# A change to a kernel

A Trainium2 kernel in raw Bass. Each change is traced through the code before it is run; then its result is given, and at the end why.

## The inputs

The reference program's inputs, by name, type and shape:

~~~text
L0_attn_a_x: float32 [8, 256, 128]
L0_attn_a_in_proj_w: float32 [512, 128]
L0_attn_a_in_proj_b: float32 [512]
L0_attn_a_conv_w: float32 [256, 1, 4]
L0_attn_a_conv_b: float32 [256]
L0_attn_a_x_proj_w: float32 [40, 256]
L0_attn_a_dt_proj_w: float32 [256, 8]
L0_attn_a_dt_proj_b: float32 [256]
L0_attn_a_A_log: float32 [256, 16]
L0_attn_a_D_param: float32 [256]
L0_attn_a_out_proj_w: float32 [128, 256]
L0_attn_a_out_proj_b: float32 [128]
L0_attn_b_W: float32 [384, 128]
L0_attn_b_b: float32 [384]
L0_ffn_w_qr: float32 [4, 128]
L0_ffn_w_kvr: float32 [4, 128]
L0_ffn_w_q: float32 [4, 512, 128]
L0_ffn_w_kv: float32 [4, 1024, 128]
L0_ffn_w_out: float32 [4, 128, 512]
L0_ffn_null_kv: float32 [2, 4, 8, 1, 64]
L0_ffn_null_token: float32 [1, 1, 128]
L1_attn_a_W_qk: float32 [128, 128]
L1_attn_a_W_v: float32 [128, 128]
L1_attn_a_alibi_slope: float32 [1]
L1_attn_b_w_attn: float32 [384, 128]
L1_attn_b_w_proj: float32 [128, 128]
L1_ffn_W_r: float32 [128, 128]
L1_ffn_W_k: float32 [128, 128]
L1_ffn_W_v: float32 [128, 128]
L1_ffn_mu_r: float32 [128]
L1_ffn_mu_k: float32 [128]
L2_attn_a_Wq: float32 [128, 128]
L2_attn_a_bq: float32 [128]
L2_attn_a_Wk: float32 [128, 128]
L2_attn_a_bk: float32 [128]
L2_attn_a_Wv: float32 [128, 128]
L2_attn_a_bv: float32 [128]
L2_attn_a_Wo: float32 [128, 128]
L2_attn_a_bo: float32 [128]
L2_attn_a_R: float32 [8, 8]
L2_attn_b_Wq: float32 [128, 128]
L2_attn_b_bq: float32 [128]
L2_attn_b_Wk: float32 [128, 128]
L2_attn_b_bk: float32 [128]
L2_ffn_router_w: float32 [128, 8]
L2_ffn_router_b: float32 [8]
L2_ffn_w1: float32 [8, 128, 512]
L2_ffn_b1: float32 [8, 512]
L2_ffn_w2: float32 [8, 512, 128]
L2_ffn_b2: float32 [8, 128]
L2_ffn_ow1: float32 [128, 512]
L2_ffn_ob1: float32 [512]
L2_ffn_ow2: float32 [512, 128]
L2_ffn_ob2: float32 [128]
L3_attn_a_Wq: float32 [1024, 128]
L3_attn_a_bq: float32 [1024]
L3_attn_a_Wk: float32 [1024, 128]
L3_attn_a_bk: float32 [1024]
L3_attn_a_Wv: float32 [1024, 128]
L3_attn_a_bv: float32 [1024]
L3_attn_a_Wo: float32 [128, 1024]
L3_attn_a_bo: float32 [128]
L3_attn_b_Wq: float32 [128, 128]
L3_attn_b_Wk: float32 [128, 128]
L3_attn_b_Wv: float32 [128, 128]
L3_attn_b_Wo: float32 [128, 128]
L3_ffn_in_proj_w: float32 [4, 384, 128]
L3_ffn_in_proj_b: float32 [4, 384]
L3_ffn_out_proj_w: float32 [4, 128, 128]
L3_ffn_out_proj_b: float32 [4, 128]
L3_ffn_ln1_w: float32 [4, 128]
L3_ffn_ln1_b: float32 [4, 128]
L3_ffn_lin1_w: float32 [4, 512, 128]
L3_ffn_lin1_b: float32 [4, 512]
L3_ffn_lin2_w: float32 [4, 128, 512]
L3_ffn_lin2_b: float32 [4, 128]
L3_ffn_ln2_w: float32 [4, 128]
L3_ffn_ln2_b: float32 [4, 128]
L3_ffn_gate_w: float32 [4, 128]
L3_ffn_gate_b: float32 [4]
~~~

## The kernel

This version passes the check below. Parts that the changes do not touch are left out, as marked.

~~~python
from contextlib import ExitStack
import concourse.bass as bass
import numpy as np
from concourse import mybir
F32 = mybir.dt.float32
BF16 = mybir.dt.bfloat16
ALU = mybir.AluOpType
ACT = mybir.ActivationFunctionType
AX_X = mybir.AxisListType.X
P = 128
B, T, D = 8, 256, 128
TT = T // P
NT = B * TT
# ... lines 14 to 20 left out
    def __init__(self, nc, name):
        self.nc, self.name, self.stack, self.sems = nc, name, ExitStack(), []
    def sb(self, name, shape, dt=F32):
        return self.stack.enter_context(self.nc.sbuf_tensor(f"{self.name}_{name}", shape, dt))
    def ps(self, name, shape, dt=F32):
        return self.stack.enter_context(self.nc.psum_tensor(f"{self.name}_{name}", shape, dt))
    def sem(self, name):
        s = self.nc.alloc_semaphore(f"{self.name}_{name}")
        self.sems.append(s)
        return s
# ... lines 31 to 37 left out
class Steps:
    def __init__(self, eng, sem):
        self.eng, self.sem, self.n = eng, sem, 0
    def mark(self, ins):
        self.n += 1
        ins.then_inc(self.sem, 1)
# ... lines 44 to 48 left out
    def restart(self):
# ... lines 50 to 56 stand in the diff
        veps = st.sb("veps", [P, NT])
        rstd = st.sb("rstd", [P, NT])
        hTp = st.ps("hTp", [P, 4, 512])
        stats_done, aggr_done, veps_done = st.sem("stats"), st.sem("aggr"), st.sem("veps")
        rstd_done, h_done, turned = st.sem("rstd"), st.sem("h"), st.sem("turned")
        loaded = st.sem("loaded")
        with nc.Block() as block:
            if big is not None:
                which, iota = big
                @block.sync
                def _(sp):
# ... lines 68 to 70 left out
                    sp.dma_start(g.BIG[:, half:width], g.a[which][:, half:width]).then_inc(loaded, 16)
# ... lines 72 to 87 stand in the diff
            def _(pool):
# ... lines 89 to 97 stand in the diff
                        .then_inc(rstd_done, 1)
# ... lines 99 to 105 stand in the diff
            def _(act):
# ... lines 107 to 110 left out
    def __init__(self):
        self.at, self.n, self.parts = {}, 0, []
# ... lines 113 to 125 left out
class SlotPlan:
    H, HD, HP, NC = 16, 8, 4, 4
# ... lines 128 to 130 left out
    def __init__(self, units, early, late, extra, mask=None, first=(), maxima=True):
        self.units, self.U, self.mask = units, units * self.NC, mask
        self.lag = 1 if mask is None else 2
        self.steps = range(-1, self.U + extra)
        self.tables = early, late
        self.keys, self.queries, self.masked = self.KEYS[mask], self.QUERIES[mask], self.MASKED.get(mask)
        self.n = [hi - lo for lo, hi in self.queries]
        self.width = sum(self.n)
        self.first = list(first) + [("qk", 0), ("v", 0)]
        order = self.first[:]
        for u in self.steps:
            order += self.early(u)
            if maxima and u + 1 < self.U:
                order.append(("m", u + 1))
            order += self.late(u)
        self.number = {item: n for n, item in enumerate(order)}
# ... lines 147 to 162 left out
        return self.pair(4 * u + 4, p)
# ... lines 164 to 169 stand in the diff
    def __init__(self, st):
        self.zeroed = st.sem("zeroed")
        self.v_zeroed = st.sem("v_zeroed")
        self.qk_first = [st.sem(f"qk_first{c}") for c in range(4)]
        self.cut = st.sem("cut")
        self.x_mm = st.sem("x_mm")
        self.x_used = st.sem("x_used")
        self.stored = st.sem("stored")
        self.qk_in = st.sem("qk_in")
        self.scored = st.sem("scored")
        self.maxed = st.sem("maxed")
        self.st_mm = st.sem("st_mm")
        self.expd = st.sem("expd")
        self.masked = st.sem("masked")
        self.pv = st.sem("pv")
        self.oc_cp = st.sem("oc_cp")
        self.turned = st.sem("turned")
        self.recip = st.sem("recip")
# ... lines 188 to 228 stand in the diff
class SlotBuffers:
    def __init__(self, st, a):
        self.qk = st.sb("qk", [P, 2, 2, a.NC, T])
        self.pk = st.sb("pk", [P, 2, 2, T])
        self.qA = st.sb("qA", [P, 2, T])
        self.v = st.sb("v", [P, 2, TT, a.H, 32])
        self.negm = st.sb("negm", [P, 2, TT, P])
        self.sT = st.sb("sT", [P, a.lag + 1, a.HP, TT * a.n[0]])
        self.oc = st.sb("oc", [P, 2, T])
        self.rden = st.sb("rden", [P, 2, TT, a.HP])
        self.o = st.sb("o", [P, 2, TT, D])
        self.oT = st.sb("oT", [P, T])
        self.R = st.ps("R", [P, 6, 512])
        self.X = st.ps("X", [P, 512])
        self.OB = st.ps("OB", [P, 512])
        self.sems = SlotSems(st)
def slot_setup_pool(pool, a, b):
    pool.memset(b.negm[:], 0.0).then_inc(b.sems.zeroed, 1)
    pool.memset(b.qk[:, 1, 0, :, :], 0.0).then_inc(b.sems.zeroed, 1)
# ... lines 248 to 314 left out
def slot_scores_pe(pe, g, a, b, u):
# ... lines 316 to 322 left out
    S = [b.R[:, a.scores_at(u, h // 2), :][:, h % 2, :] for h in range(a.HP)]
# ... lines 324 to 411 left out
        ins = pool.affine_select(out=m[:, :, 0:P], in_=m[:, :, 0:P], compare_op=ALU.is_ge, fill=0.0, base=0,
                                 pattern=[[0, 2 * TT], [1, P]], channel_multiplier=-1)
# ... lines 414 to 421 left out
def slot_max_dve(dve, a, b, u, p):
    s = b.sems
    dve.wait_ge(s.scored, 2 * u + p + 1)
    S = b.R[:, a.scores_at(u, p), :]
    at = slice(64 * p + a.HD, 64 * p + a.HD + 33, 32)
    if a.mask is None:
        ins = dve.tensor_reduce(b.negm[:, u % 2, :, at].rearrange("p t h -> p h t"),
                                S.rearrange("p h (t k) -> p h t k", t=TT), AX_X, ALU.max, negate=True)
# ... lines 430 to 440 left out
def slot_norm_dve(dve, a, b, j):
# ... lines 442 to 447 left out
    dve.tensor_tensor(b.o[:, r % 2, :, 32 * c:32 * (c + 1)].rearrange("p t (h e) -> p t h e", h=a.HP),
# ... lines 449 to 467 stand in the diff
        with nc.Block() as block:
            @block.sync
            def _(sp):
                for r in range(B):
# ... lines 472 to 491 stand in the diff
# ... lines 492 to 519 left out
            def _(act):
# ... lines 521 to 536 left out
                for u in a.steps:
# ... lines 538 to 544 left out
                    for item in a.late(u):
# ... lines 546 to 556 stand in the diff
# ... lines 557 to 568 left out
                    if 0 <= j < U:
                        r, c = divmod(j, NC)
                        if c == 0 and r >= 2:
                            if project:
                                dve.wait_ge(s.x_mm, a.number[("t", r - 2)] + 1)
# ... lines 574 to 583 stand in the diff
                 "high_copied", "high_masked", "pv", "oc_cp", "turned", "den", "recip", "o_norm")
        (self.zeroed, self.v_zeroed, self.x_mm, self.x_used, self.bent, self.phi, self.stored, self.qk_in, self.scored,
         self.low_masked, self.high_copied, self.high_masked, self.pv, self.oc_cp, self.turned, self.den, self.recip,
         self.o_norm) = [st.sem(n) for n in names]
        self.qk_first = [st.sem(f"qk_first{c}") for c in range(4)]
class LinearBuffers:
    def __init__(self, st, a):
        self.qk = st.sb("qk", [P, 2, 2, a.NC, T])
        self.pk = st.sb("pk", [P, 2, 2 * T])
        self.ex = st.sb("ex", [P, 2 * T])
        self.v = st.sb("v", [P, 2, TT, a.H, 32])
        self.sT = st.sb("sT", [P, a.lag + 1, a.HP, TT * a.n[0]])
        self.oc = st.sb("oc", [P, 2, T])
        self.rden = st.sb("rden", [P, 2, TT, a.HP])
        self.o = st.sb("o", [P, 2, TT, D])
        self.oT = st.sb("oT", [P, T])
        self.S = st.ps("S", [P, a.HP, 512])
        self.X = st.ps("X", [P, 512])
# ... lines 602 to 608 stand in the diff
    U, NC, HP = a.U, a.NC, a.HP
    scratch = nc.dram_tensor(f"{name}_scratch", (2, P, 2 * T), F32).ap()
# ... lines 611 to 617 stand in the diff
            return t[:, 2 * p:2 * p + 2, :].rearrange("p h (k q) -> p (h k) q", k=TT)[:, :, 0:P]
        with nc.Block() as block:
            @block.sync
            def _(sp):
                for r in range(B):
# ... lines 623 to 636 left out
                    if r >= 2:
                        sp.wait_ge(s.scored, 2 * NC * (r - 1))
                    of = scratch[r % 2].rearrange("(c h e) (n t) -> h e n c t", c=NC, h=HP, n=2)
                    for h in range(HP):
# ... lines 641 to 657 stand in the diff
# ... lines 658 to 759 left out
            def _(dve):
# ... lines 761 to 773 left out
                def norm(j):
# ... lines 775 to 783 left out
                    dve.tensor_tensor(b.o[:, r % 2, :, 32 * c:32 * (c + 1)].rearrange("p t (h e) -> p t h e", h=HP),
# ... lines 785 to 795 stand in the diff
                    for what, r in a.early(u):
                        if what == "y":
                            dve.wait_ge(s.x_mm, a.number[("y", r)] + 1)
                            xb = g.x[:, TT * r:TT * r + TT, :]
                            dve.tensor_tensor(xb, xb, b.X[:, 0:T].rearrange("p (t d) -> p t d", t=TT), ALU.add)\
                               .then_inc(s.x_used, 1)
                    if 0 <= u < U:
                        mask_low(u)
                    if 0 <= u - a.lag < U:
                        norm(u - a.lag)
# ... lines 806 to 816 stand in the diff
    a = SlotPlan(UNITS, early, late, 14)
    U, NC = a.U, a.NC
    scale = a.HD ** -0.5
    scratch = nc.dram_tensor(f"{name}_scratch", (2, P, 2 * T), F32).ap()
    with Stage(nc, name) as st:
# ... lines 822 to 829 left out
# ... lines 830 to 836 stand in the diff
# ... lines 837 to 845 left out
        stats = st.sb("stats", [P, 2, TT, 6])
        mv = st.sb("mv", [P, 2, TT, 2])
        veps = st.sb("veps", [P, 2, TT])
        rstd = st.sb("rstd", [P, 2, TT])
# ... lines 850 to 870 left out
        def at_step(u, c, rel):
            r = u // NC + rel
            return r if u % NC == c and 0 <= r < UNITS else None
        with nc.Block() as block:
            @block.sync
            def _(sp):
# ... lines 877 to 890 left out
                for r in range(UNITS):
# ... lines 892 to 896 left out
                    if r + 2 < UNITS:
                        sp.wait_ge(s.x_mm, max(a.number[("v", r)], a.number[("qk", r)]) + 1)
                        sp.wait_ge(s.x_used, a.number[("qk", r)] + 1)
# ... lines 900 to 909 stand in the diff
                    pool.wait_ge(veps_done, count)
                    pool.tensor_tensor(rstd[:, n, :], veps[:, n, :], g.neg_half[:, 0:TT], ALU.pow)\
                        .then_inc(rstd_ready, 1)
                moments = 0
                scaled = 0
                for u in a.steps:
# ... lines 916 to 935 left out
                    if (r := at_step(u, 1, -3)) is not None:
# ... lines 937 to 939 left out
# ... lines 940 to 945 stand in the diff
# ... lines 946 to 1006 left out
            def _(act):
# ... lines 1008 to 1038 left out
                for u in a.steps:
# ... lines 1040 to 1046 left out
                    for item in a.late(u):
# ... lines 1048 to 1060 stand in the diff
                    of = masked if k else lg
# ... lines 1062 to 1100 left out
                for u in a.steps:
# ... lines 1102 to 1143 left out
                    if (r := at_step(u, 1, -3)) is not None:
                        dve.wait_ge(rstd_ready, powers)
# ... lines 1146 to 1148 left out
                        ins.then_inc(r2_norm, 1)
                    if (r := at_step(u, 2, -3)) is not None:
                        dve.wait_ge(r2_scaled, 2 * r + 2)
# ... lines 1152 to 1158 stand in the diff
    scale = HD ** -0.5
    FRONT, TURN, PV, PROJ = 2, 2, 3, 4
# ... lines 1161 to 1166 left out
    number = {item: n for n, item in enumerate(item for u in steps for item in fronts(u) + projected(u))}
    with Stage(nc, name) as st:
# ... lines 1169 to 1178 left out
        S = st.ps("S", [P, 2, 2, 512])
        PT = st.ps("PT", [P, 2, 512])
        O = st.ps("O", [P, 512])
        X = st.ps("X", [P, 512])
# ... lines 1183 to 1188 stand in the diff
            def _(pool):
                pool.tensor_tensor(g.x[:], g.x[:], g.w("L3a_bo").unsqueeze(1).to_broadcast([P, NT, D]), ALU.add)\
                    .then_inc(bo_added, 1)
                for u in range(U):
                    pool.wait_ge(recip, u + 1)
# ... lines 1194 to 1199 stand in the diff
                    n = number[item]
                    if n:
                        pe.wait_ge(x_used, n)
                for u in steps:
                    if 0 <= u < U:
                        pe.wait_ge(x_used, number[("qk", u)] + 1)
# ... lines 1206 to 1289 left out
            def _(dve):
                dve.wait_ge(bias, 1)
                for u in steps:
# ... lines 1293 to 1311 left out
                    for item in projected(u):
# ... lines 1313 to 1315 left out
                        dve.wait_ge(x_mm, number[item] + 1)
# ... lines 1317 to 1322 stand in the diff
        d = st.sb("d", [P, 2, C])
# ... lines 1324 to 1330 left out
        (mu_ready, diff, mixed_k, mixed_r, k_mm, relu, squared, r_mm, v_mm, sig, multiplied, added) = [
            st.sem(n) for n in ("mu_ready", "diff", "mixed_k", "mixed_r", "k_mm", "relu", "squared", "r_mm",
                                "v_mm", "sig", "multiplied", "added")]
# ... lines 1334 to 1396 left out
def kernel_attention_stage(nc, g, name):
    C = 512
    H, HD = 16, 8
    inv = HD ** -0.5
    with Stage(nc, name) as st:
# ... lines 1402 to 1422 left out
        with nc.Block() as block:
# ... lines 1424 to 1524 left out
            def _(dve):
# ... lines 1526 to 1548 left out
                for j in range(8 + 2):
# ... lines 1550 to 1552 left out
                    if n >= 0:
                        dve.wait_ge(y_mm, n + 1)
                        xb = g.x[:, TT * n:TT * n + TT, :]
                        dve.tensor_tensor(xb, xb, Y[:, 0:T].rearrange("p (t n) -> p t n", t=TT), ALU.add)\
                           .then_inc(y_add, 1)
# ... lines 1558 to 1564 stand in the diff
# ... lines 1565 to 1569 left out
    with Stage(nc, name) as st:
# ... lines 1571 to 1581 left out
        bufT = st.sb("bufT", [P, NS])
# ... lines 1583 to 1586 left out
# ... lines 1587 to 1593 stand in the diff
            HT = sr.ps("HT", [P, 4, C])
            loaded, turned, hT_cp, steps_done, logits, onehot_ready, counted = [
                sr.sem(n) for n in ("loaded", "h_turned", "hT_cp", "steps", "logits", "onehot", "counted")]
            with nc.Block() as block:
                @block.sync
                def _(sp):
# ... lines 1600 to 1605 left out
                    sp.wait_ge(cleared, 1)
                    sp.dma_start(sent.rearrange("(k p) d -> p k d", p=P), bufT[:].rearrange("p (k d) -> p k d", d=D))\
                      .then_inc(sent_zero, 16)
                    if big is not None:
# ... lines 1610 to 1619 stand in the diff
# ... lines 1620 to 1638 left out
                        act.activation(g.hT[:, r * T:(r + 1) * T], HT[:, r % 4, 0:T], ACT.Copy).then_inc(hT_cp, 1)
# ... lines 1640 to 1651 stand in the diff
                                             g.w("moe_rb").unsqueeze(1).to_broadcast([P, NT, E]), ALU.add))
# ... lines 1653 to 1675 left out
        with Stage(nc, name + "e") as se:
            H = se.ps("H", [P, 2, C])
# ... lines 1678 to 1856 left out
def alibi_attention_stage(nc, g, name):
    scale = D ** -0.5
    with Stage(nc, name) as st:
# ... lines 1860 to 1869 left out
        S = st.ps("S", [P, 2, 512])
# ... lines 1871 to 2295 left out
class RoutedPlan:
    G, NB = 4, 4
    UNITS = 4 * B
    GROUPS = UNITS // NB
    TAIL = 5
    def __init__(self):
        self.steps = []
        for i in range(self.UNITS + self.TAIL):
            items = []
            if i == 0:
                items += self.front(0, "gather") + self.front(0, "q") + self.front(0, "k")
            if i < self.UNITS:
                items.append(("v", i))
                nxt = i // self.NB + 1
                if nxt < self.GROUPS and i % self.NB:
                    items += self.front(nxt, ("gather", "q", "k")[i % self.NB - 1])
            if 0 <= i - 1 < self.UNITS:
                items.append(("turn", i - 1))
            self.steps.append(items)
        self.number = {item: n for n, item in enumerate(item for s in self.steps for item in s)}
# ... lines 2316 to 2318 left out
    def unit(self, i):
# ... lines 2320 to 2326 stand in the diff
    wq, wk, wv, wo = g.big("r_wq"), g.big("r_wk"), g.big("r_wv"), g.big("r_wo")
    with Stage(nc, name) as st:
        sig = st.sb("sig", [P, TT, B, 2 * G])
        slot = st.sb("slot", [P, TT, B, 2 * G])
        rcount = st.sb("rcount", [P, TT, B])
# ... lines 2332 to 2338 stand in the diff
            best = sr.sb("best", [ROWS, 8])
            mask_kv = sr.sb("mask_kv", [ROWS, T])
            mask = sr.sb("mask", [ROWS, T])
# ... lines 2342 to 2353 left out
            with nc.Block() as block:
# ... lines 2355 to 2364 left out
                def _(pool):
# ... lines 2366 to 2372 stand in the diff
                    for r in range(B + 1):
# ... lines 2374 to 2409 left out
                    act.activation(nw[:].rearrange("h s d -> h (s d)"), NW[0:H, :], ACT.Copy)
# ... lines 2411 to 2422 stand in the diff
# ... lines 2423 to 2447 left out
        with Stage(nc, name + "a") as sa:
# ... lines 2449 to 2465 left out
            S = sa.ps("S", [P, 2, 512])
            PT = sa.ps("PT", [P, 512])
# ... lines 2468 to 2473 stand in the diff
# ... lines 2474 to 2477 left out
            with nc.Block() as block:
# ... lines 2479 to 2625 left out
                def _(pool):
                    def scale_onehots(group):
# ... lines 2628 to 2633 left out
                        for k in range(NB):
# ... lines 2635 to 2637 left out
                            if u >= 2 * NB:
                                pool.wait_ge(f_mm, plan.number[("turn", u - 2 * NB)] + 1)
                            pool.tensor_tensor(sq[:, u % (2 * NB), :, :], oh[:, k, :, 0:NQ],
                                               sig[:, :, b, s:s + 1].to_broadcast([P, TT, NQ]), ALU.mult)
                            pool.tensor_tensor(oh[:, k, :, NQ + NK:], oh[:, k, :, NQ:NQ + NK],
# ... lines 2643 to 2649 stand in the diff
# ... lines 2650 to 2659 left out
                def _(dve):
# ... lines 2661 to 2672 left out
                    for i in range(U + plan.TAIL):
# ... lines 2674 to 2703 left out
                        if 0 <= j < U:
# ... lines 2705 to 2707 left out
                            else:
                                dve.wait_ge(added, TT * (j - B + 1))
                            dve.wait_ge(scattered, j + 1)
                            for h in range(TT):
                                xt = g.x[:, TT * b + h, :]
# ... lines 2713 to 2718 stand in the diff
            return stack.enter_context(nc.sbuf_tensor("all_" + name, shape, dt))
        self.a = a
        self.at = weights.at
        self.x = sb("x", [P, NT, D])
        self.h = sb("h", [P, NT, D])
        self.hT = sb("hT", [P, NTOK + 2 * T])
        self.W = sb("W", [P, weights.n])
        self.first_columns = weights.first_columns
        self.w_rest = nc.alloc_semaphore("w_rest")
        self.enc_layout = weights.enc_layout
        self.big_at = {**weights.routed.at, **weights.moe.at}
        self.big_n = {"routed": weights.routed.n, "moe": weights.moe.n}
        self.ident = sb("ident", [P, P])
        self.ident_bf = sb("ident_bf", [P, P], BF16)
        self.ones = sb("ones", [P, P])
        self.neg_half = sb("neg_half", [P, NT])
        self.eps = sb("eps", [P, TT])
        self.causal01 = sb("causal01", [P, T])
        self.masks = {m: sb(f"mask_{m}", [P, TT, T], BF16) for m in ("causal", "window")}
    def w(self, name):
        c, n, rows = self.at[name]
        return self.W[0:rows, c:c + n]
# ... lines 2741 to 2800 left out
# ... lines 2801 to 2806 stand in the diff
# ... lines 2807 to 2809 left out
        big = ExitStack()
        for n in layers:
# ... lines 2812 to 2814 left out
            if n == min({9, 11} & set(layers), default=None):
                load = ("moe", P)
# ... lines 2817 to 2848 stand in the diff
                big.close()
# ... lines 2850 to 2868 left out
    W = Weights()
# ... lines 2870 to 2885 left out
    W.first_columns = W.n
# ... lines 2887 to 2974 left out
    W.enc_layout = (experts[0][0].at, experts[0][0].n, experts[0][1].at, experts[0][1].n)
    W.enc_a = np.stack([e[0].packed() for e in experts])
    W.enc_b = np.stack([e[1].packed() for e in experts])
# ... lines 2978 to 3011 left out
~~~

## The check

Each version is built for the chip and then run in the instruction-level simulator with its race detector on. The run must end, and the outputs must be finite and agree with the reference within bounds. A version can fail by a data race, a semaphore race, a deadlock, NaN or inf, wrong values, a read of memory that it has not written, or a refusal by the build. The simulator fills memory that was never written with NaN and refuses most reads of bytes that still belong to an earlier tile.

## Change 1, to the kernel above

~~~diff
--- before.py
+++ after.py
@@ -50,7 +50,9 @@
         self.wait()
         self.eng.sem_clear(self.sem)
         self.n = 0
-def layer_norm_stage(nc, g, name, big=None):
+def layer_norm_stage(nc, g, name, big=None, have=0):
+    first = TT * have
+    groups = [range(t, min(t + 4, NT)) for t in range(first, NT, 4)]
     with Stage(nc, name) as st:
         stats = st.sb("stats", [P, NT, 6])
         mv = st.sb("mean_var", [P, NT, 2])
@@ -72,16 +74,16 @@
                     sp.wait_ge(loaded, 32)
             @block.vector
             def _(dve):
-                for c in range(5):
-                    if c < 4:
-                        for t in range(4 * c, 4 * c + 4):
+                for c in range(len(groups) + 1):
+                    if c < len(groups):
+                        for t in groups[c]:
                             dve.bn_stats(stats[:, t, :], g.x[:, t, :]).then_inc(stats_done, 1)
-                        for t in range(4 * c, 4 * c + 4):
-                            dve.wait_ge(stats_done, t + 1)
+                        for t in groups[c]:
+                            dve.wait_ge(stats_done, t - first + 1)
                             dve.bn_aggr(mv[:, t, :], stats[:, t, :]).then_inc(aggr_done, 1)
                     if c >= 1:
                         dve.wait_ge(rstd_done, c)
-                        for t in range(4 * c - 4, 4 * c):
+                        for t in groups[c - 1]:
                             dve.tensor_scalar(g.h[:, t, :], g.x[:, t, :], mv[:, t, 0:1], rstd[:, t:t + 1],
                                               ALU.subtract, ALU.mult).then_inc(h_done, 1)
             @block.gpsimd
@@ -89,9 +91,9 @@
                 if big is not None:
                     pool.iota(g.iota_free[:], pattern=[[1, iota]], base=0, channel_multiplier=0,
                               allow_small_or_imprecise_dtypes=True)
-                for c in range(4):
-                    tiles = slice(4 * c, 4 * c + 4)
-                    pool.wait_ge(aggr_done, 4 * c + 4)
+                for c, group in enumerate(groups):
+                    tiles = slice(group[0], group[-1] + 1)
+                    pool.wait_ge(aggr_done, group[-1] - first + 1)
                     pool.tensor_scalar(veps[:, tiles], mv[:, tiles, 1], LN_EPS, None, ALU.add).then_inc(veps_done, 1)
                     pool.wait_ge(veps_done, c + 1)
                     pool.tensor_tensor(rstd[:, tiles], veps[:, tiles], g.neg_half[:, tiles], ALU.pow)\
@@ -99,7 +101,8 @@
             @block.tensor
             def _(pe):
                 for t in range(NT):
-                    pe.wait_ge(h_done, t + 1)
+                    if t >= first:
+                        pe.wait_ge(h_done, t - first + 1)
                     pe.transpose(hTp[:, t // 4, (t % 4) * P:(t % 4 + 1) * P], g.h[:, t, :],
                                  g.ident[:]).then_inc(turned, 1)
             @block.scalar
@@ -164,6 +167,9 @@
     def turns(self, u, c):
         r = u // self.NC + 2
         return r if 0 <= u < self.U and u % self.NC == c and r < self.units else None
+    def behind(self, u, c, rel):
+        r = u // self.NC - rel
+        return r if u % self.NC == c and 0 <= r < self.units else None
     def ends(self, j):
         return j // self.NC if 0 <= j < self.U and j % self.NC == self.NC - 1 else None
 class SlotSems:
@@ -188,41 +194,52 @@
         self.o_norm = st.sem("o_norm")
         self.o_taken = st.sem("o_taken")
 class BatchNorms:
-    def __init__(self, st, batches):
-        self.batches = batches
-        self.stats = st.sb("ln_stats", [P, 2, TT, 6])
-        self.mv = st.sb("ln_mv", [P, 2, TT, 2])
-        self.veps = st.sb("ln_veps", [P, 2, TT])
-        self.rstd = st.sb("ln_rstd", [P, 2, TT])
-        self.stats_done = st.sem("ln_stats_done")
-        self.var_ready = st.sem("ln_var_ready")
-        self.veps_done = st.sem("ln_veps_done")
-        self.rstd_ready = st.sem("ln_rstd_ready")
-        self.h_ready = st.sem("ln_h_ready")
+    def __init__(self, st, first=0, name="ln"):
+        self.first = first
+        self.stats = st.sb(f"{name}_stats", [P, 2, TT, 6])
+        self.mv = st.sb(f"{name}_mv", [P, 2, TT, 2])
+        self.veps = st.sb(f"{name}_veps", [P, 2, TT])
+        self.rstd = st.sb(f"{name}_rstd", [P, 2, TT])
+        self.stats_done = st.sem(f"{name}_stats_done")
+        self.var_ready = st.sem(f"{name}_var_ready")
+        self.veps_done = st.sem(f"{name}_veps_done")
+        self.rstd_ready = st.sem(f"{name}_rstd_ready")
+        self.h_ready = st.sem(f"{name}_h_ready")
     def moments_dve(self, dve, g, r):
-        if r >= 2:
-            dve.wait_ge(self.h_ready, r - 1)
+        n = r - self.first
+        if n >= 2:
+            dve.wait_ge(self.h_ready, n - 1)
         for t in range(TT):
-            dve.bn_stats(self.stats[:, r % 2, t, :], g.x[:, TT * r + t, :]).then_inc(self.stats_done, 1)
+            dve.bn_stats(self.stats[:, n % 2, t, :], g.x[:, TT * r + t, :]).then_inc(self.stats_done, 1)
         for t in range(TT):
-            dve.wait_ge(self.stats_done, TT * r + t + 1)
-            ins = dve.bn_aggr(self.mv[:, r % 2, t, :], self.stats[:, r % 2, t, :])
+            dve.wait_ge(self.stats_done, TT * n + t + 1)
+            ins = dve.bn_aggr(self.mv[:, n % 2, t, :], self.stats[:, n % 2, t, :])
         ins.then_inc(self.var_ready, 1)
     def power_pool(self, pool, g, r):
-        pool.wait_ge(self.var_ready, r + 1)
-        pool.tensor_tensor(self.veps[:, r % 2, :], self.mv[:, r % 2, :, 1], g.eps[:, 0:TT], ALU.add)\
+        n = r - self.first
+        pool.wait_ge(self.var_ready, n + 1)
+        pool.tensor_tensor(self.veps[:, n % 2, :], self.mv[:, n % 2, :, 1], g.eps[:, 0:TT], ALU.add)\
             .then_inc(self.veps_done, 1)
-        pool.wait_ge(self.veps_done, r + 1)
-        pool.tensor_tensor(self.rstd[:, r % 2, :], self.veps[:, r % 2, :], g.neg_half[:, 0:TT], ALU.pow)\
+        pool.wait_ge(self.veps_done, n + 1)
+        pool.tensor_tensor(self.rstd[:, n % 2, :], self.veps[:, n % 2, :], g.neg_half[:, 0:TT], ALU.pow)\
             .then_inc(self.rstd_ready, 1)
     def apply_dve(self, dve, g, r):
-        dve.wait_ge(self.rstd_ready, r + 1)
+        n = r - self.first
+        dve.wait_ge(self.rstd_ready, n + 1)
         for t in range(TT):
-            ins = dve.tensor_scalar(g.h[:, TT * r + t, :], g.x[:, TT * r + t, :], self.mv[:, r % 2, t, 0:1],
-                                    self.rstd[:, r % 2, t:t + 1], ALU.subtract, ALU.mult)
+            ins = dve.tensor_scalar(g.h[:, TT * r + t, :], g.x[:, TT * r + t, :], self.mv[:, n % 2, t, 0:1],
+                                    self.rstd[:, n % 2, t:t + 1], ALU.subtract, ALU.mult)
         ins.then_inc(self.h_ready, 1)
+    def rest_dve(self, dve, g):
+        for r in range(self.first, min(self.first + 2, B)):
+            self.moments_dve(dve, g, r)
+        for r in range(self.first, B):
+            self.apply_dve(dve, g, r)
+            if r + 2 < B:
+                self.moments_dve(dve, g, r + 2)
     def turn_pe(self, pe, g, r, to):
-        pe.wait_ge(self.h_ready, r + 1)
+        if r >= self.first:
+            pe.wait_ge(self.h_ready, r - self.first + 1)
         for t in range(TT):
             last = pe.transpose(to[:, t * P:(t + 1) * P], g.h[:, TT * r + t, :], g.ident[:])
         return last
@@ -449,19 +466,22 @@
                       tk[:, :, :, 0:a.HD],
                       b.rden[:, j % 2, :, :].unsqueeze(3).to_broadcast([P, TT, a.HP, a.HD]), ALU.mult)\
        .then_inc(s.o_norm, 1)
-def slot_attention_stage(nc, g, name, W, scale, mask=None, project=False):
+def slot_attention_stage(nc, g, name, W, scale, mask=None, project=False, have=0, leave=0):
     early, late = {0: [("qk", 1)], 1: [("v", 1)]}, {3: [("h", 2)]}
     if project:
         early[3], late[2] = [("y", -1)], [("t", -1)]
     a = SlotPlan(B, early, late, 4, mask, [("h", 0), ("h", 1)])
     U, NC = a.U, a.NC
+    MOMENTS, POWER, APPLY = ((0, 2), (0, 2), (2, 2)) if project else ((2, 1), (3, 1), (0, 2))
     scratch = nc.dram_tensor(f"{name}_scratch", (2, P, 2 * T), F32).ap()
     with Stage(nc, name) as st:
         b = SlotBuffers(st, a)
         s = b.sems
-        ln = BatchNorms(st, B)
+        ln = BatchNorms(st, have)
+        nx = BatchNorms(st, 0, "next")
         bqs = st.sb("bqs", [P, 1])
         bias = st.sem("bias")
+        x_done = st.sem("x_done")
         wq, wk, wv = (g.w(W + n) for n in ("wq", "wk", "wv"))
         has_bias = g.has(W + "bq")
         hT = [g.hT[:, r * T:(r + 1) * T] for r in range(B)]
@@ -472,20 +492,23 @@
                     slot_store_sp(sp, a, b, scratch, r)
             @block.gpsimd
             def _(pool):
-                ln.power_pool(pool, g, 0)
-                ln.power_pool(pool, g, 1)
+                for r in range(have, 2):
+                    ln.power_pool(pool, g, r)
                 slot_setup_pool(pool, a, b)
-                for u in range(U + a.lag):
+                for u in range(U + 2):
                     if u < U and mask is not None:
                         slot_cut_pool(pool, a, b, u)
-                    if (r := a.turns(u, 1)) is not None:
+                    if (r := a.turns(u, 1)) is not None and r >= have:
                         ln.power_pool(pool, g, r)
                     if not project and (r := a.ends(u - a.lag)) is not None:
                         xb = g.x[:, TT * r:TT * r + TT, :]
                         pool.wait_ge(s.o_norm, u - a.lag + 1)
                         pool.tensor_tensor(xb, xb, b.o[:, r % 2, :, :], ALU.add).then_inc(s.o_taken, 1)
                         pool.wait_ge(s.o_taken, r + 1)
-                        pool.tensor_tensor(xb, xb, g.w(W + "bv").unsqueeze(1).to_broadcast([P, TT, D]), ALU.add)
+                        pool.tensor_tensor(xb, xb, g.w(W + "bv").unsqueeze(1).to_broadcast([P, TT, D]), ALU.add)\
+                            .then_inc(x_done, 1)
+                    if (r := a.behind(u, *POWER)) is not None and r < leave:
+                        nx.power_pool(pool, g, r)
             @block.tensor
             def _(pe):
                 def other(item):
@@ -546,11 +569,11 @@
                         other(item)
             @block.vector
             def _(dve):
-                ln.moments_dve(dve, g, 0)
-                ln.moments_dve(dve, g, 1)
+                for r in range(have, 2):
+                    ln.moments_dve(dve, g, r)
                 slot_setup_q_dve(dve, a, b)
-                ln.apply_dve(dve, g, 0)
-                ln.apply_dve(dve, g, 1)
+                for r in range(have, 2):
+                    ln.apply_dve(dve, g, r)
                 slot_setup_v_dve(dve, a, b)
                 for u in a.steps:
                     if u + 1 < U:
@@ -574,10 +597,18 @@
                             else:
                                 dve.wait_ge(s.o_taken, r - 1)
                         slot_norm_dve(dve, a, b, j)
-                    if (r := a.turns(u, 1)) is not None:
+                    if (r := a.turns(u, 1)) is not None and r >= have:
                         ln.moments_dve(dve, g, r)
-                    if (r := a.turns(u, 2)) is not None:
+                    if (r := a.turns(u, 2)) is not None and r >= have:
                         ln.apply_dve(dve, g, r)
+                    if (r := a.behind(u, *MOMENTS)) is not None and r < leave:
+                        if project:
+                            dve.wait_ge(s.x_used, a.number[("y", r)] + 1)
+                        else:
+                            dve.wait_ge(x_done, r + 1)
+                        nx.moments_dve(dve, g, r)
+                    if (r := a.behind(u, *APPLY)) is not None and r < leave:
+                        nx.apply_dve(dve, g, r)
 class LinearSems:
     def __init__(self, st):
         names = ("zeroed", "v_zeroed", "x_mm", "x_used", "bent", "phi", "stored", "qk_in", "scored", "low_masked",
@@ -602,7 +633,7 @@
         self.O = st.ps("O", [P, 512])
         self.TK = st.ps("TK", [P, 512])
         self.sems = LinearSems(st)
-def linear_attention_stage(nc, g, name):
+def linear_attention_stage(nc, g, name, have=0, leave=0):
     early = {2: [("t", -1)], 3: [("y", -1)]}
     late = {0: [("qk", 1)], 1: [("v", 1)], 3: [("h", 2)]}
     a = SlotPlan(B, early, late, 5, "causal", [("h", 0), ("h", 1)], maxima=False)
@@ -611,7 +642,8 @@
     with Stage(nc, name) as st:
         b = LinearBuffers(st, a)
         s = b.sems
-        ln = BatchNorms(st, B)
+        ln = BatchNorms(st, have)
+        nx = BatchNorms(st, 0, "next")
         wq, wk, wv, wo = (g.w("L1b_" + n) for n in ("wq", "wk", "wv", "wo"))
         hT = [g.hT[:, r * T:(r + 1) * T] for r in range(B)]
         def diagonal(t, p):
@@ -641,17 +673,20 @@
                         sp.dma_start(b.qk[32 * h:32 * h + a.HD, r % 2, :, :, :], of[h]).then_inc(s.qk_in, 16)
             @block.gpsimd
             def _(pool):
-                ln.power_pool(pool, g, 0)
-                ln.power_pool(pool, g, 1)
+                for r in range(have, 2):
+                    ln.power_pool(pool, g, r)
                 pool.memset(b.qk[:, 1, :, :, :], 0.0).then_inc(s.zeroed, 1)
-                for u in range(U):
-                    pool.wait_ge(s.high_copied, u + 1)
-                    m = diagonal(b.sT[:, u % (a.lag + 1), :, :], 1)
-                    pool.affine_select(out=m, in_=m, compare_op=ALU.is_ge, fill=0.0, base=0,
-                                       pattern=[[0, 2 * TT], [1, P]], channel_multiplier=-1)\
-                        .then_inc(s.high_masked, 1)
-                    if (r := a.turns(u, 1)) is not None:
+                for u in range(U + 1):
+                    if u < U:
+                        pool.wait_ge(s.high_copied, u + 1)
+                        m = diagonal(b.sT[:, u % (a.lag + 1), :, :], 1)
+                        pool.affine_select(out=m, in_=m, compare_op=ALU.is_ge, fill=0.0, base=0,
+                                           pattern=[[0, 2 * TT], [1, P]], channel_multiplier=-1)\
+                            .then_inc(s.high_masked, 1)
+                    if (r := a.turns(u, 1)) is not None and r >= have:
                         ln.power_pool(pool, g, r)
+                    if (r := a.behind(u, 0, 2)) is not None and r < leave:
+                        nx.power_pool(pool, g, r)
             @block.tensor
             def _(pe):
                 def other(item):
@@ -785,11 +820,11 @@
                                       tk[:, :, :, 0:a.HD],
                                       b.rden[:, j % 2, :, :].unsqueeze(3).to_broadcast([P, TT, HP, a.HD]), ALU.mult)\
                        .then_inc(s.o_norm, 1)
-                ln.moments_dve(dve, g, 0)
-                ln.moments_dve(dve, g, 1)
+                for r in range(have, 2):
+                    ln.moments_dve(dve, g, r)
                 dve.memset(b.qk[:, 0, :, :, :], 0.0).then_inc(s.zeroed, 1)
-                ln.apply_dve(dve, g, 0)
-                ln.apply_dve(dve, g, 1)
+                for r in range(have, 2):
+                    ln.apply_dve(dve, g, r)
                 slot_setup_v_dve(dve, a, b)
                 phi(0)
                 for u in a.steps:
@@ -806,11 +841,16 @@
                     for what, r in a.late(u):
                         if what == "qk":
                             phi(r)
-                    if (r := a.turns(u, 1)) is not None:
+                    if (r := a.turns(u, 1)) is not None and r >= have:
                         ln.moments_dve(dve, g, r)
-                    if (r := a.turns(u, 2)) is not None:
+                    if (r := a.turns(u, 2)) is not None and r >= have:
                         ln.apply_dve(dve, g, r)
-def encoder_stage(nc, g, name):
+                    if (r := a.behind(u, 0, 2)) is not None and r < leave:
+                        dve.wait_ge(s.x_used, a.number[("y", r)] + 1)
+                        nx.moments_dve(dve, g, r)
+                    if (r := a.behind(u, 2, 2)) is not None and r < leave:
+                        nx.apply_dve(dve, g, r)
+def encoder_stage(nc, g, name, have=0, leave=0):
     E, UNITS, NF = 4, 2 * B, 4
     early = {0: [("qk", 1)], 1: [("f1", -2)], 2: [("y", -1)], 3: [("f3", -2)]}
     late = {0: [("t1", -2)], 1: [("t", -1)], 2: [("f2", -2)], 3: [("v", 1)]}
@@ -830,7 +870,8 @@
         pick_rows = st.sb("pick_rows", [B, B, 2])
         gate_rows = st.sb("gate_rows", [B, B, 2])
         lg, ex, gate, masked, cand = (z[:, n, :] for n in range(5))
-        ln = BatchNorms(st, B)
+        ln = BatchNorms(st, have)
+        nx = BatchNorms(st, 0, "next")
         (summed, logits, chain, expd, pick_rows_done, picks_mm, numbers, gate_rows_done, gates_mm, lg_done) = [
             st.sem(n) for n in ("summed", "logits", "chain", "gate_expd", "pick_rows_done", "picks_mm", "numbers",
                                 "gate_rows_done", "gates_mm", "lg_done")]
@@ -900,10 +941,11 @@
                         load(r + 2, "a")
             @block.gpsimd
             def _(pool):
-                for r in range(B):
+                for r in range(have, min(have + 2, B)):
                     ln.power_pool(pool, g, r)
-                    if r == 1:
-                        slot_setup_pool(pool, a, b)
+                slot_setup_pool(pool, a, b)
+                for r in range(have + 2, B):
+                    ln.power_pool(pool, g, r)
                 def power(n, count):
                     pool.wait_ge(var_ready, count)
                     pool.tensor_tensor(veps[:, n, :], mv[:, n, :, 1], g.eps[:, 0:TT], ALU.add).then_inc(veps_done, 1)
@@ -940,6 +982,8 @@
                         pool.tensor_tensor(r2[:], r2[:], rows_of(r, "n2b"), ALU.add).then_inc(r2_scaled, 1)
                         pool.wait_ge(r2_scaled, 2 * r + 2)
                         pool.sem_inc(weights_free, 1)
+                    if (r := at_step(u, 0, -4)) is not None and r % 2 and r // 2 < leave:
+                        nx.power_pool(pool, g, r // 2)
             @block.tensor
             def _(pe):
                 def other(item):
@@ -1048,13 +1092,8 @@
                         other(item)
             @block.vector
             def _(dve):
-                ln.moments_dve(dve, g, 0)
-                ln.moments_dve(dve, g, 1)
+                ln.rest_dve(dve, g)
                 slot_setup_q_dve(dve, a, b)
-                for r in range(B):
-                    ln.apply_dve(dve, g, r)
-                    if r + 2 < B:
-                        ln.moments_dve(dve, g, r + 2)
                 d = Steps(dve, chain)
                 iota = g.w("enc_iota")
                 def pick(k):
@@ -1152,7 +1191,12 @@
                         xb = tokens(g.x, r)
                         dve.scalar_tensor_tensor(out=xb, in0=r2[:], scalar=gates[:, r:r + 1], in1=xb, op0=ALU.mult,
                                                  op1=ALU.add).then_inc(unit_done, 1)
-def wide_attention_stage(nc, g, name):
+                    if (r := at_step(u, 3, -3)) is not None and r % 2 and r // 2 < leave:
+                        dve.wait_ge(unit_done, r + 1)
+                        nx.moments_dve(dve, g, r // 2)
+                    if (r := at_step(u, 1, -4)) is not None and r % 2 and r // 2 < leave:
+                        nx.apply_dve(dve, g, r // 2)
+def wide_attention_stage(nc, g, name, leave=0):
     H, HD = 16, 64
     NC = H * HD // P
     U = B * NC
@@ -1183,6 +1227,8 @@
         (bias, bo_added, x_mm, x_used, scored, maxed, expd, recip, normed, turned, prT_cp, pv, oT_cp) = [
             st.sem(n) for n in ("bias", "bo_added", "x_mm", "x_used", "scored", "maxed", "expd", "recip", "normed",
                                 "turned", "prT_cp", "pv", "oT_cp")]
+        nx = BatchNorms(st, 0, "next")
+        left = {NC * (r + 1) + PROJ: r for r in range(leave)}
         wq, wk, wv, wo, bq, bk, bv = (g.w("L3a_" + n) for n in ("wq", "wk", "wv", "wo", "bq", "bk", "bv"))
         with nc.Block() as block:
             @block.gpsimd
@@ -1194,6 +1240,8 @@
                     p = pr[:, u % 3, :, :, :].rearrange("p h t k -> p (h t) k")
                     pool.tensor_tensor(p, p, rinv[:, u % 3, :, :].rearrange("p h t -> p (h t)").unsqueeze(2)
                                        .to_broadcast([P, 2 * TT, T]), ALU.mult).then_inc(normed, 1)
+                    if u in left:
+                        nx.power_pool(pool, g, left[u])
             @block.tensor
             def _(pe):
                 def use_bank(item):
@@ -1317,6 +1365,12 @@
                         xb = g.x[:, TT * b:TT * b + TT, :]
                         dve.tensor_tensor(xb, xb, X[:, 0:T].rearrange("p (t d) -> p t d", t=TT), ALU.add)\
                            .then_inc(x_used, 1)
+                    if u in left:
+                        r = left[u]
+                        dve.wait_ge(x_used, number[("y", NC * r + NC - 1)] + 1)
+                        nx.moments_dve(dve, g, r)
+                    if u - 2 in left:
+                        nx.apply_dve(dve, g, left[u - 2])
 def channel_mix_stage(nc, g, name):
     C = 512
     with Stage(nc, name) as st:
@@ -1558,7 +1612,7 @@
                         dve.wait_ge(y_add, n + 1)
                         dve.tensor_tensor(xb, xb, g.w("L2a_bo").unsqueeze(1).to_broadcast([P, TT, D]), ALU.add)
 MOE_E, MOE_CAP, MOE_H = 8, 160, 512
-def moe_stage(nc, g, name, big=None):
+def moe_stage(nc, g, name, big=None, have=0):
     E, CAP, C = MOE_E, MOE_CAP, 512
     NS = E * CAP
     NBLK = NS // P
@@ -1587,7 +1641,7 @@
         yT = st.sb("yT", [P, NS])
         cleared, back_zero, sent_zero = [st.sem(n) for n in ("cleared", "back_zero", "sent_zero")]
         with Stage(nc, name + "r") as sr:
-            ln = BatchNorms(sr, B)
+            ln = BatchNorms(sr, have)
             L = sr.ps("L", [P, C])
             CU = sr.ps("CU", [P, C])
             TO = sr.ps("TO", [P, C])
@@ -1610,10 +1664,11 @@
                         sp.wait_ge(loaded, 32)
                 @block.gpsimd
                 def _(pool):
-                    for r in range(B):
+                    for r in range(have, min(have + 2, B)):
                         ln.power_pool(pool, g, r)
-                        if r == 1:
-                            pool.memset(bufT[:], 0.0).then_inc(cleared, 1)
+                    pool.memset(bufT[:], 0.0).then_inc(cleared, 1)
+                    for r in range(have + 2, B):
+                        ln.power_pool(pool, g, r)
                     pool.memset(back[:], 0.0).then_inc(back_zero, 1)
                 @block.tensor
                 def _(pe):
@@ -1640,12 +1695,7 @@
                 @block.vector
                 def _(dve):
                     d = Steps(dve, steps_done)
-                    ln.moments_dve(dve, g, 0)
-                    ln.moments_dve(dve, g, 1)
-                    for r in range(B):
-                        ln.apply_dve(dve, g, r)
-                        if r + 2 < B:
-                            ln.moments_dve(dve, g, r + 2)
+                    ln.rest_dve(dve, g)
                     iota = g.w("moe_iota").unsqueeze(1).to_broadcast([P, NT, E])
                     dve.wait_ge(logits, 1)
                     d.done(dve.tensor_tensor(lg[:], L[:, 0:NT * E].rearrange("p (t e) -> p t e", t=NT),
@@ -2320,7 +2370,7 @@
         group, k = divmod(i, self.NB)
         g_, half = divmod(group, 2)
         return g_, half * self.NB + k
-def routed_attention_stage(nc, g, name, big=None):
+def routed_attention_stage(nc, g, name, big=None, have=0, leave=0):
     plan = RoutedPlan()
     U, NB, G, H, DH, NQ, NK = plan.UNITS, plan.NB, plan.G, 8, 64, 128, 64
     ROWS = B * 2 * G
@@ -2332,7 +2382,7 @@
         missed = st.sb("missed", [P, TT, B])
         nw = st.sb("nw", [H, 4, D])
         with Stage(nc, name + "r") as sr:
-            ln = BatchNorms(sr, B)
+            ln = BatchNorms(sr, have)
             lg = sr.sb("lg", [P, TT, B, 2 * G])
             row = sr.sb("row", [ROWS, T])
             work = sr.sb("work", [ROWS, T])
@@ -2366,7 +2416,7 @@
                     if big is not None:
                         pool.iota(g.iota_free[:], pattern=[[1, iota]], base=0, channel_multiplier=0,
                                   allow_small_or_imprecise_dtypes=True)
-                    for r in range(B):
+                    for r in range(have, B):
                         ln.power_pool(pool, g, r)
                 @block.tensor
                 def _(pe):
@@ -2411,12 +2461,7 @@
                 @block.vector
                 def _(dve):
                     d = Steps(dve, steps)
-                    ln.moments_dve(dve, g, 0)
-                    ln.moments_dve(dve, g, 1)
-                    for r in range(B):
-                        ln.apply_dve(dve, g, r)
-                        if r + 2 < B:
-                            ln.moments_dve(dve, g, r + 2)
+                    ln.rest_dve(dve, g)
                     dve.wait_ge(logits, 1)
                     dve.tensor_copy(lg[:], L[:, 0:NT * 2 * G].rearrange("p (b h j) -> p h b j", b=B, h=TT))\
                        .then_inc(lg_ready, 1)
@@ -2468,6 +2513,8 @@
             OT = sa.ps("OT", [P, 512])
             OUT = sa.ps("OUT", [P, 512])
             X = sa.ps("X", [P, 512])
+            nx = BatchNorms(sa, 0, "next")
+            left = {U - B + 5 + r: r for r in range(leave)}
             (onehots, scaled, nullk, f_mm, f_cp, scored, maxed, shifted, expd, summed, recip, normed, turned,
              prT_cp, pv, oT_cp, projected, o_cp, scattered, added, nulled) = [
                 sa.sem(n) for n in ("onehots", "scaled", "nullk", "f_mm", "f_cp", "scored", "maxed", "shifted",
@@ -2643,7 +2690,11 @@
                                                sig[:, :, b, G + s:G + s + 1].to_broadcast([P, TT, NK]),
                                                ALU.mult).then_inc(scaled, 1)
                     scale_onehots(0)
-                    for i in range(U):
+                    for i in range(U + plan.TAIL):
+                        if i - 1 in left:
+                            nx.power_pool(pool, g, left[i - 1])
+                        if i >= U:
+                            continue
                         if i % NB == 0 and i // NB + 1 < plan.GROUPS:
                             scale_onehots(i // NB + 1)
                         pool.wait_ge(recip, i + 1)
@@ -2713,6 +2764,12 @@
                                 dve.scalar_tensor_tensor(out=xt, in0=X[:, h * D:(h + 1) * D],
                                                          scalar=rcount[:, h, b:b + 1], in1=xt,
                                                          op0=ALU.mult, op1=ALU.add).then_inc(added, 1)
+                        if i - 2 in left:
+                            nx.apply_dve(dve, g, left[i - 2])
+                        if i in left:
+                            r = left[i]
+                            dve.wait_ge(added, TT * (U - B + r + 1))
+                            nx.moments_dve(dve, g, r)
 class Globals:
     def __init__(self, nc, stack, weights, a):
         def sb(name, shape, dt=F32):
@@ -2801,6 +2858,7 @@
 LAYERS = ["L0_attn_a", "L0_ffn", "L0_attn_b", "L0_ffn", "L1_attn_a", "L1_ffn", "L1_attn_b", "L1_ffn",
           "L2_attn_a", "L2_ffn", "L2_attn_b", "L2_ffn", "L3_attn_a", "L3_ffn", "L3_attn_b", "L3_ffn"]
 OWN_NORM = ("L1_attn_b", "L0_ffn", "L2_ffn", "L0_attn_b", "L2_attn_b", "L3_attn_b", "L3_ffn")
+LEFT = {"L0_ffn": 6, "L0_attn_b": 7, "L1_attn_b": 7, "L2_attn_b": 7, "L3_attn_a": 7, "L3_ffn": 7, "L3_attn_b": 7}
 def build_program(nc, weights, a, layers=range(16)):
     with ExitStack() as stack:
         g = Globals(nc, stack, weights, a)
@@ -2817,32 +2875,35 @@
             if load is not None:
                 place_big(nc, g, *load, n, big)
             name = LAYERS[n]
+            have = LEFT.get(LAYERS[n - 1], 0) if n and n - 1 in layers else 0
+            leave = LEFT.get(name, 0)
             if name not in OWN_NORM:
-                layer_norm_stage(nc, g, f"ln{n}", load)
+                layer_norm_stage(nc, g, f"ln{n}", load, have)
             if name == "L0_attn_a":
                 mamba_stage(nc, g, f"s{n}")
             elif name == "L0_ffn":
-                routed_attention_stage(nc, g, f"s{n}", load)
+                routed_attention_stage(nc, g, f"s{n}", load, have, leave)
             elif name == "L0_attn_b":
-                slot_attention_stage(nc, g, f"s{n}", "L0b_", 8 ** -0.5, mask="causal")
+                slot_attention_stage(nc, g, f"s{n}", "L0b_", 8 ** -0.5, mask="causal", have=have, leave=leave)
             elif name == "L2_attn_b":
-                slot_attention_stage(nc, g, f"s{n}", "L2b_", 128 ** -0.5)
+                slot_attention_stage(nc, g, f"s{n}", "L2b_", 128 ** -0.5, have=have, leave=leave)
             elif name == "L1_attn_b":
-                linear_attention_stage(nc, g, f"s{n}")
+                linear_attention_stage(nc, g, f"s{n}", have, leave)
             elif name == "L1_attn_a":
                 alibi_attention_stage(nc, g, f"s{n}")
             elif name == "L3_attn_a":
-                wide_attention_stage(nc, g, f"s{n}")
+                wide_attention_stage(nc, g, f"s{n}", leave)
             elif name == "L1_ffn":
                 channel_mix_stage(nc, g, f"s{n}")
             elif name == "L2_attn_a":
                 kernel_attention_stage(nc, g, f"s{n}")
             elif name == "L2_ffn":
-                moe_stage(nc, g, f"s{n}", load)
+                moe_stage(nc, g, f"s{n}", load, have)
             elif name == "L3_ffn":
-                encoder_stage(nc, g, f"s{n}")
+                encoder_stage(nc, g, f"s{n}", have, leave if n + 1 in layers else 0)
             elif name == "L3_attn_b":
-                slot_attention_stage(nc, g, f"s{n}", "L3b_", 8 ** -0.5, mask="window", project=True)
+                slot_attention_stage(nc, g, f"s{n}", "L3b_", 8 ** -0.5, mask="window", project=True, have=have,
+                                     leave=leave)
             if n == 0:
                 wait_stage(nc, g)
             if n in (3, 11):
~~~

### Trace

1. Hunks in order.
- `layer_norm_stage`: `first = TT*have`, `groups`. Loops of DVE, Pool and PE are renumbered; semaphores `stats_done`, `aggr_done`, `rstd_done`, `h_done`.
- `behind(u, c, rel)` is a new helper of `SlotPlan`.
- `BatchNorms(st, first, name)`: counters and the two-slot index use `n = r - first`. `rest_dve` is new, and `turn_pe` waits only for `r >= first`.
- Slot, linear, encoder, wide and routed stages: a new `BatchNorms` `nx` writes `g.h` for batches below `leave`. `x_done` is new in slot. Pool loops are lengthened.
- Moe, encoder and routed: prologues use `have`.
- `LEFT` and `build_program`: `have` comes from the previous layer.

2. Who leaves what to whom? Layers by index: 1 and 3 are L0_ffn (leave 6), 2 is L0_attn_b (7), 6 L1_attn_b, 10 L2_attn_b, 12 L3_attn_a, 13 L3_ffn, 14 L3_attn_b (each 7). Receivers: 2 gets 6, 3 gets 7, 4 gets 6 through `layer_norm_stage`, 7 gets 7 through the same, 11 gets 7, 13, 14 and 15 get 7. Layer 15 leaves 0 because 16 is not in `layers`. Every receiver takes `have`. Layers 5, 8, 9, 10 and 12 follow layers absent from `LEFT` or get 0 correctly.

3. `layer_norm_stage`, have=7: first=14, groups=[range(14,16)]. DVE `stats_done` waits 1, 2. Pool waits `aggr_done` for 15-14+1=2, and two increments arrive. `rstd_done` is waited for 1. PE t=0..13 have no wait; t=14, 15 wait 1, 2. With have=6: first=12, one group of four, waits 4 and 1..4. With have=0: four groups, the same counts as before. Unwritten `stats`, `mv` and `rstd` columns are never read, since `tiles` starts at 14 or 12. Counts agree.

4. `BatchNorms` with first=7: n=0, slot 0, waits `stats_done` 1, 2, `var_ready` 1, `veps_done` 1, `rstd_ready` 1. PE waits `h_ready` 1. `rest_dve`: moments for range(7,8), apply 7, then r+2=9 stops. Pool in the encoder: range(7, min(9,8)) is 7, then range(9,8) is empty. Moe is the same. Routed: range(7,8). With first=0 `rest_dve` gives moments 0, 1, then apply r, moments r+2, as removed. Left out are possible other users of `ln.h_ready` counts in these stages; none is printed.

5. Slot stage prologue, have=6 or 7: `range(have,2)` is empty. For r=7, `turns(u,1)` holds at u=21 and `turns(u,2)` at 22, while the ("h",2) item for 7 is in `late[3]` at u=23. For r=6: 17, 18, 19. DVE moments, Pool power and DVE apply all fall before the PE's need. Fine.

6. Slot without project, `(2,1),(3,1),(0,2)`. Batch r is final when Pool does the `bv` add at u=4r+3+lag: 4r+5 for causal, 4r+4 for no mask. DVE moments come at u=4r+6 with `wait_ge(x_done, r + 1)`, Pool power at 4r+7, apply at 4r+8. r=6: 30, 31, 32. DVE steps end at U+3=35 and Pool at 33. Could Pool and DVE block each other? Pool reaches the add of 4r+5 after `o_norm` of unit 4r+3, which DVE issues before its step 4r+6 ends. Pool's power wait at 4r+7 needs only DVE step 4r+6, itself waiting on a Pool instruction two iterations back. No cycle. Pool's u=33 with lag 1 calls `ends(32)`, which is None.

7. Slot with project and linear: y for r is in `early[3]` with -1, at u=4r+7. Moments are at 4r+8, behind `wait_ge(s.x_used, number[("y", r)] + 1)`; apply at 4r+10. r=6: moments 32, power 32, apply 34. Slot Pool range(34) covers 32, linear Pool range(33) covers 32, and DVE runs to 35 and 36. Linear's Pool guards the mask with `u < U`. Pool waits at u for DVE's end of step u, but its own `high_masked` for u is already issued, so DVE needs nothing later from Pool.

8. Two-slot reuse in `nx`: `if n >= 2` waits `h_ready` n-1, the apply of n-2. Slot: apply r-2 is at 4r, moments r at 4r+6. Linear and project: apply r-2 at 4r+2, moments r at 4r+8. The apply is always issued earlier, so the wait can be met, and it protects stats, mv and rstd.

9. Does `nx` overwrite a `g.h` still being read? PE turned h of r at u=4(r-2)+3, long before. The y or `o_norm` completion for r descends from those transposes through hT, qk/v, scores and pv. `x_done` or `x_used` therefore orders the overwrite.

10. Wide: `left` keys are NC(r+1)+4, NC=8: 12..60 for r=0..6. Unit 8r+7 is projected by PROJ=4 steps later, at 8r+11, one step before. Pool range(64) covers 60, DVE applies at 62, and U=64 lies beyond. Pool at 60 first sends `normed` 61, then waits for DVE step 60's moments. PE turns unit u at u+2, so recip 60 must precede step 62; the exact DVE step is in left-out lines. h is read only by the earlier norm stage, as far as printed.

11. Routed: `left` keys 29+r, r=0..5. With U-B=24, batch r is final at unit 24+r, five steps on at 29+r, matching TAIL=5. The wait is `added` TT*(25+r), two increments per unit: 50 for r=0. The new tests stand at loop level, after the `j` block. Step 31 applies 0, then takes moments 2, whose `h_ready` wait is 1: met by that order. Last apply is at 36, the last of range(37); Pool's last power is at i=35, and `continue` skips units beyond 31. Gathers for group 7 are items of step 25, before any overwrite of h. Pool iteration 30 waits DVE step 29, which needs `scattered` 25, from units long normed.

12. Encoder: U=64, steps to 77. Odd r: `unit_done` at 4(r+3)+2, moments +3, power at 4(r+4), apply one later. r=13: 66, 67, 68, 69. `unit_done` is one per unit, and the wait is r+1. Batch r//2 is complete after the odd unit, given two units per batch; the definition of `tokens` is left out, but `pick_rows` [B,B,2] agrees. Pool's `r2_scaled` 2r+2 is sent at its step with c=1, before DVE's wait at c=2.

13. Cross-stage reads without a wait: `turn_pe` for r < first reads `g.h` written in an earlier `nc.Block()`. Block ends separate the stages, as `g.x` already requires. In the slot and linear stages PSUM reuse for those transposes rests on the `x_used` wait, which the change leaves alone. No PSUM operand reaches Pool: its new operands are `veps`, `rstd`, `mv`, `eps`, `neg_half`, all SBUF.

14. Space: `nx` adds 96+16+16+16=144 bytes per partition before padding, and five or six semaphores; the totals cannot be formed from the print. The names differ by `next_`, so no clash.

15. Weighing: all counts, ranges and tails close. The riskiest access is the apply in routed and encoder overwriting `g.h` within the stage that consumes it. It is closed by `dve.wait_ge(added, TT * (U - B + r + 1))` and `dve.wait_ge(unit_done, r + 1)`. The remaining doubt is a left-out wait on `ln.h_ready` or a left-out late reader of h. The forecast is that the version passes.

Verdict before the run: it passes the check (chance of passing: 80 in 100).

### Result

The version passed the check. It also gave the right result on a Trainium2 chip.

## Why change 1 passed

A near version deadlocked:

~~~text
DeadlockException: Deadlock detected!
simulate(): machine quiescent with 32 timeline(s) still parked — deadlock:
  core 0 I-4929: parked on SemWait { wait: SyncWait { sync_type: semaphore, id: 117, ant_name: Some("s1a_normed"), wait_mode: sem_ge_imm, wait_value: Some(64), wait_reg: None }, receive_overhead_ns: 29 }
  core 0 I-5468: parked on SemWait { wait: SyncWait { sync_type: semaphore, id: 109, ant_name: Some("s1a_f_mm"), wait_mode: sem_ge_imm, wait_value: Some(128), wait_reg: None }, receive_overhead_ns: 8 }
[cut]
~~~

From that version to this one:

~~~diff
--- before.py
+++ after.py
@@ -2692,6 +2692,6 @@
                     scale_onehots(0)
                     for i in range(U + plan.TAIL):
-                        if i in left:
-                            nx.power_pool(pool, g, left[i])
+                        if i - 1 in left:
+                            nx.power_pool(pool, g, left[i - 1])
                         if i >= U:
                             continue
@@ -2765,10 +2765,10 @@
                                                          scalar=rcount[:, h, b:b + 1], in1=xt,
                                                          op0=ALU.mult, op1=ALU.add).then_inc(added, 1)
+                        if i - 2 in left:
+                            nx.apply_dve(dve, g, left[i - 2])
                         if i in left:
                             r = left[i]
                             dve.wait_ge(added, TT * (U - B + r + 1))
                             nx.moments_dve(dve, g, r)
-                        if i - 2 in left:
-                            nx.apply_dve(dve, g, left[i - 2])
 class Globals:
     def __init__(self, nc, stack, weights, a):
~~~

The easiest place to break is the routed stage, where batches end one step apart. With `left = {U - B + 5 + r: r for r in range(leave)}`, `U` 32 and `B` 8, the keys are 29 to 34.

At DVE step 31, `moments_dve` for batch 2 executes `dve.wait_ge(self.h_ready, n - 1)`, a wait for 1. Only `apply_dve` of batch 0, due in the same step, makes that increment. This version issues `nx.apply_dve(dve, g, left[i - 2])` first.

The near version issued it after the moments, so DVE's wait stood ahead of the only instruction that could meet it, on its own in-order queue. Its Pool loop also ran `power_pool` under `if i in left`. At iteration 31 it waited for `var_ready` 3, which those moments never gave, before unit 31's `normed`.

That fits the parked wait for `s1a_normed` 64, likely unit 31 at two increments per unit. The message does not name the DVE wait; the `s1a_f_mm` wait is likely downstream.

Here Pool's `if i - 1 in left` puts that power in iteration 32, after unit 31's normalisation. Whether the DVE swap alone would suffice is not run. The rule comes from the code: a queue cannot pass a wait whose only increment it issues later. The VectorE queue's strict FIFO is from the Trainium skill's TensorE page.

The trace in hindsight. The forecast was right. Step 11 decided it: "Step 31 applies 0, then takes moments 2, whose h_ready wait is 1: met by that order". It also placed Pool's power one iteration late.

Step 14 is false: "96+16+16+16=144 bytes". `mv` is [P, 2, TT, 2] in fp32, 32 bytes, so the sum is 96+32+16+16=160.

Step 15 ranked the overwrite of `g.h` as riskiest; the near version's run shows that the apply-before-moments order was the tighter spot.

Steps 4, 10 and 12 leaned on left-out lines for other `h_ready` users, the wide stage's recip step and `tokens`. The pass settles these for the simulator run, and the chip gave the right result.

To carry over. When per-batch work with two slots is spread over the steps of an in-order queue, work out the step at which the reuse wait of item n meets the release by item n-2; if both fall in one step, check that the release is issued first. Check also that the partner engine's wait does not stand ahead of work on which the increment it waits for depends.
